# A change to a kernel

A Trainium2 kernel in raw Bass. Each change is traced through the code before it is run; then its result is given, and at the end why.

## The inputs

From the reference program:

~~~python
kernel_name = 'mk_conv_attn_hybrid_d2_conv_nhwc128_r4_942bb1'
~~~

The reference program's inputs, by name, type and shape:

~~~text
x: float32 [16, 56, 56, 32]
L0_conv_norm1_g: float32 [32]
L0_conv_norm1_b: float32 [32]
L0_conv_qkv_w: float32 [96, 32]
L0_conv_qkv_b: float32 [96]
L0_conv_out_w: float32 [32, 32]
L0_conv_out_b: float32 [32]
L0_conv_pe_table: float32 [4, 169]
L0_conv_norm2_g: float32 [32]
L0_conv_norm2_b: float32 [32]
L0_conv_mlp_w1: float32 [128, 32]
L0_conv_mlp_b1: float32 [128]
L0_conv_mlp_w2: float32 [32, 128]
L0_conv_mlp_b2: float32 [32]
L1_attn_Wq: float32 [32, 32]
L1_attn_bq: float32 [32]
L1_attn_Wk: float32 [32, 32]
L1_attn_bk: float32 [32]
L1_attn_Wv: float32 [32, 32]
L1_attn_bv: float32 [32]
L1_ffn_gate_w: float32 [16, 32]
L1_ffn_gate_b: float32 [16]
L1_ffn_weight1: float32 [16, 33, 128]
L1_ffn_weight2: float32 [16, 129, 32]
~~~

## The kernel

This version passes the check below. Parts that the changes do not touch are left out, as marked.

~~~python
from contextlib import ExitStack
import numpy as np
import concourse.bass as bass
from concourse import mybir
F32 = mybir.dt.float32
F16 = mybir.dt.float16
ALU = mybir.AluOpType
ACT = mybir.ActivationFunctionType
AX_X = mybir.AxisListType.X
B, H, W, C = 16, 56, 56, 32
S = H * W
WS, SHIFT, NH = 7, 3, 4
# ... lines 13 to 15 left out
GB = 4
G = B // GB
NC = H // WS
CT = WS * W
# ... lines 20 to 23 left out
T = 128
NT = -(-S // T)
TL = S - (NT - 1) * T
KN = 448
NK = S // KN
QC = 4 * T
NQ = -(-S // QC)
E, TOP, EH = 16, 8, 128
DEPTH = 4
LAG = 2
PB = 8
NEG = -3.0e38
FP = NK * NT
VS_GN = 2 * G
VS_REP = VS_GN + 2
VS_FOLD = VS_REP + 4
VS_BV = VS_FOLD + 1
VS_STAGE0 = VS_BV + 2
# ... lines 42 to 48 stand in the diff
def shape_constants():
    p = np.arange(128)
    c = np.zeros((128, NCONST), np.float32)
    def put(name, value):
        at, w = CONST[name]
        c[:, at:at + w] = value
    same = (p[:, None] // C == p[None, :] // C).astype(np.float32)
    put("ident", np.eye(128))
    put("negident", -np.eye(128))
    put("mean", same / C)
    put("center", np.eye(128) - same / C)
    pair, ch = np.meshgrid(np.arange(2), np.arange(C), indexing="ij")
    put("vhead", (ch // HD).reshape(1, -1) == 2 * pair.reshape(1, -1) + p[:, None] // 64)
# ... lines 62 to 68 stand in the diff
            mix[i, g * C + i], mix[C - 1, g * C + i] = 1, -1
        mix[C, g * C + C - 1] = 1
    put("vmix", mix)
    put("one", 1.0)
    put("eps", 1e-5)
    return c
def conv_attention_moe(nc, a, cst_d, out):
    ctx = ExitStack()
    with ctx:
# ... lines 78 to 105 left out
        wvo = sb("wvo", [128, C + 1])
# ... lines 107 to 112 left out
        tok = sb("tok", [128, B, NT, C])
# ... lines 114 to 116 left out
        ARENA = 22240
        arena = sb("arena", [128, ARENA])
        at = [0]
        def carve(n, parts=128):
            v = arena[0:parts, at[0]:at[0] + n]
            at[0] += n
            assert at[0] <= ARENA
            return v
# ... lines 125 to 145 left out
        rt = carve(CT)
        at[0] = 0
        xgr = [carve(S) for _ in range(2)]
        rgr = [carve(S) for _ in range(2)]
# ... lines 150 to 154 left out
        w1e = carve(E * EH, C + 1).rearrange("p (e h) -> p e h", e=E)
        w2e = carve(E * C).rearrange("p (e c) -> p e c", e=E)
        w2b = carve(E, C)
        ua = carve(QC)
# ... lines 159 to 162 left out
        lnv = carve(5 * NT).rearrange("p (i t) -> p i t", i=5)
        late_at = at[0]
        assert at[0] <= 6 * S
        at[0] = 6 * S
        vf = [carve(NT * C).rearrange("p (t n) -> p t n", t=NT) for _ in range(2)]
        mxp = carve(2 * (FP + 1)).rearrange("p (i n) -> p i n", i=2)
        half = sb("half", [128, NT])
        at[0] = 0
# ... lines 171 to 180 stand in the diff
        at[0] = late_at
        mk = [carve(S), lg[0]]
        pe_ = carve(S)
        assert late_at + S <= 6 * S + NT * C and NT * 128 <= 2 * S
        ps = ctx.enter_context(nc.psum_tensor("ps", [128, 8, 512], F32))
        def cv(name, parts=128, at_=0):
            o, w = CONST[name]
            return cst[at_:at_ + parts, o:o + w]
# ... lines 189 to 208 left out
        prep = {n: sem("prep_" + n) for n in ("load0", "load1", "proj", "hi", "lo", "xt", "xcopy", "rt", "rcopy", "ones", "stored_a", "stored_b")}
# ... lines 210 to 212 left out
        moe = {n: sem("moe_" + n) for n in (
            "xft", "xftc0", "xftc1", "logit", "logitc", "top", "neg", "repl", "exp", "rsum", "scale", "mk", "mt", "mtc", "ones",
            "pool", "poolc", "hid", "gelu", "out", "outc", "outt", "bdo", "scat", "add", "weights", "stored")}
# ... lines 216 to 218 left out
        out_d = out.rearrange("b h w c -> b (h w) c")
# ... lines 220 to 223 left out
        def tile_rows(t):
            return T if t < NT - 1 else TL
        def chunk_tiles(c):
# ... lines 227 to 232 stand in the diff
                steps2.append((c, [(t, 0), (t + 1, QC)], [(T, 0, 2, QC)]))
            steps2.append((c, [(NT - 1, 0)], [(TL, 0, 1, QC)]))
        per = QC // TL
        steps2.append((NQ - 1, [(t, TL * t) for t in range(2 * per)], [(T, 0, 2, QC)]))
        steps2.append((NQ - 1, [(t, TL * (t - 2 * per)) for t in range(2 * per, NT)], [(T, 0, 1, QC), (TL, 1, 1, TL)]))
        NSTEP = len(steps2)
        assert NT == 3 * per + 1 and NSTEP % DEPTH == 0
        first_of = [[x[0] for x in steps2].index(c) for c in range(NQ)]
# ... lines 241 to 264 left out
            part = range(jobs_until(x - 1) if x else 0, jobs_until(x))
            return [(j, *jobs[j]) for j in part if not (last and jobs[j][0])]
        MB = 4
# ... lines 268 to 274 stand in the diff
        assert all(x <= (first_of + [NSTEP])[c] - 1 for x, c in turn_at.items()) and len(turn_at) == NQ
        SB, AVB = 3, 3
        units, row_unit, NUNIT = [], {}, 0
        for x, (c, tiles, blocks) in enumerate(steps2):
            units.append([])
            for rows, bank, k, n in blocks:
                for m in range(bank, bank + k):
                    units[-1].append((NUNIT, m, rows, chunk_cols(c) if c < NQ - 1 else n,
                                      [(t, at_) for t, at_ in tiles if at_ // QC == m]))
                    NUNIT += 1
            if x in turn_at:
                row_unit[turn_at[x]] = NUNIT
# ... lines 287 to 289 left out
        def place_of(w, last):
            return w - int(last and w > row_unit[NQ])
        LN_AT = 24
# ... lines 293 to 298 stand in the diff
        @block.sync
        def _(sp):
            sp.dma_start(cst[:, :], cst_d).then_inc(s_cst, 16)
            count = [0]
            def load(dst, src):
                sp.dma_start(dst, src).then_inc(s_w, 16)
# ... lines 305 to 345 left out
            with sp.Fori(0, G) as g:
                with sp.Fori(0, NC) as c:
                    it = g * NC + c
                    sp.wait_ge(conv["rt"], it + 1)
                    sp.dma_start(xa_g[bass.ds(g, 1), :, bass.ds(c * CT, CT)].rearrange("o p n -> (o p) n"), xa[:, :])\
                      .then_inc(conv["stored"], 16)
                    sp.dma_start(res_g[bass.ds(g, 1), :, bass.ds(c * CT, CT)].rearrange("o p n -> (o p) n"), rt[:, :])\
                      .then_inc(conv["stored"], 16)
            sp.wait_ge(conv["stored"], 32 * G * NC)
            def load_group(g):
                sp.dma_start(xgr[g % 2], xa_g[g]).then_inc(prep[f"load{g % 2}"], 16)
                sp.dma_start(rgr[g % 2], res_g[g]).then_inc(prep[f"load{g % 2}"], 16)
# ... lines 358 to 361 left out
            def load_image(b, p, first=False):
                for k, rows in ((0, 0), (1, C), (0, 2 * C)):
                    src = qk_b[k, b] if isinstance(b, int) else qk_b[k, bass.ds(b, 1)].rearrange("o p n -> (o p) n")
                    sp.dma_start(q2[p][rows:rows + C, :], src).then_inc(att[f"load{p}"], 16)
                for k, rows in ((2, 0), (2, C), (3, 2 * C)):
                    src = qk_b[k, b] if isinstance(b, int) else qk_b[k, bass.ds(b, 1)].rearrange("o p n -> (o p) n")
                    sp.dma_start(k2[p][rows:rows + C, :], src).then_inc(att[f"load{p}"], 16)
                v = xf[:, :, b, :] if isinstance(b, int) else xf[:, :, bass.ds(b, 1), :].rearrange("p t o c -> p (t o) c")
                sp.dma_start(vf[p], v).then_inc(att[f"load{p}"], 16)
            for g in range(G):
                for a_, z, done in ((0, 4, "stored_a"), (4, NK, "stored_b")):
                    sp.wait_ge(prep["hi"], 2 * (NK * g + z))
                    sp.wait_ge(prep["lo"], 2 * (NK * g + z))
                    for k in range(4):
                        sp.dma_start(qk_g[k, g, :, KN * a_:KN * z], hl[:, k, KN * a_:KN * z]).then_inc(prep[done], 16)
                sp.wait_ge(prep["xt"], NK * (g + 1))
                sp.wait_ge(prep["rt"], NK * (g + 1))
                if g < G - 2:
                    load_group(g + 2)
                if g == G - 2:
# ... lines 382 to 384 left out
                    sp.wait_ge(prep["ones"], 3)
# ... lines 386 to 391 left out
            sp.dma_start(w1e, a["L1_ffn_weight1"].rearrange("e d h -> d e h")).then_inc(moe["weights"], 16)
            sp.dma_start(w2e, a["L1_ffn_weight2"][:, 0:EH, :].rearrange("e h o -> h e o")).then_inc(moe["weights"], 16)
            sp.dma_start(w2b, a["L1_ffn_weight2"][:, EH:EH + 1, :].rearrange("e h o -> (h o) e")).then_inc(moe["weights"], 16)
            with sp.Fori(1, B // 2) as i:
                sp.wait_ge(att["av"], (i * 2 - 1) * NSTEP)
# ... lines 397 to 411 stand in the diff
            pool.memset(wvb[:, :], 0.0).then_inc(s_clear, 1)
            pool.memset(half[:, :], -0.5).then_inc(s_clear, 1)
            pool.memset(tok[:, 0, :, :], 0.0).then_inc(s_clear, 1)
            pool.memset(tok[:, 1:B, NT - 1, :], 0.0).then_inc(s_clear, 1)
            pool.wait_ge(s_clear, 5)
            def subtract(v, u):
# ... lines 418 to 420 left out
                pool.tensor_tensor(s3, s3, mx[0:113, i, :].rearrange("p (m o) -> p m o", o=1)
                                   .broadcast_to([113, GB * NH, L]), ALU.subtract).then_inc(conv["sub"], 1)
            def probabilities(v, u):
                i = u % 2
                pool.wait_ge(conv["rsum"], v + 1)
                pool.tensor_tensor(pr[0:113, i, :].rearrange("p (m k) -> p m k", k=64)[:, :, 0:L],
                                   ex[0:113, i, :].rearrange("p (m k) -> p m k", k=L),
                                   mx[0:113, 2 + i, :].rearrange("p (m o) -> p m o", o=1)
                                   .broadcast_to([113, GB * NH, L]), ALU.mult).then_inc(conv["prob"], 1)
            def residual(n):
                pool.wait_ge(ln[2]["norm"], n + 1)
                if not (isinstance(n, int) and n == 0):
                    pool.wait_ge(conv["stored"], n * 32)
                pool.tensor_tensor(rt[:, :], t1[:, :], xa[:, :], ALU.add).then_inc(conv["rt"], 1)
# ... lines 435 to 460 left out
            pool.memset(xf[:, 0:NT - 1, :, C - 1:C], 1.0).then_inc(prep["ones"], 1)
            pool.wait_ge(prep["ones"], 1)
            pool.memset(xf[0:TL, NT - 1, :, C - 1:C], 1.0).then_inc(prep["ones"], 1)
            pool.wait_ge(prep["ones"], 2)
            pool.memset(xf[TL:T, NT - 1, :, :], 0.0).then_inc(prep["ones"], 1)
            pool.wait_ge(prep["ones"], 3)
            pool.wait_ge(prep["stored_a"], 64 * G)
            pool.wait_ge(prep["stored_b"], 64 * G)
            def tokens(b, p, c):
# ... lines 470 to 474 left out
                pool.wait_ge(att["o"], b * NQ + c + 1)
                pool.tensor_tensor(t, oa[0:rows, i, 0:k, :], t, ALU.add).then_inc(att["tok"], 1)
            def per_tile(v):
                return v.rearrange("p (t o) -> p t o", o=1).broadcast_to([128, NT, C])
            def center_slot(b):
# ... lines 480 to 485 left out
                pool.tensor_tensor(lnq[:, :, :], lnc[:, :, :], lnc[:, :, :], ALU.mult).then_inc(att["square"], 1)
            def normalize_slot(b, p=None):
# ... lines 488 to 493 left out
                pool.tensor_tensor(xf[:, :, bass.ds(k, 1), :].rearrange("p t o c -> p (t o) c"), lnc[:, :, :],
                                   per_tile(lnv[:, 4, :]), ALU.mult).then_inc(att["xf"], 1)
# ... lines 496 to 513 left out
            pool.wait_ge(att["var"], B + 1)
            pool.tensor_tensor(lnv[:, 4, :], lnv[:, 3, :], half[:, :], ALU.pow).then_inc(att["rstd"], 1)
        @block.scalar
        def _(act):
            tab = a["L0_conv_pe_table"].rearrange("h (y x) -> h y x", x=2 * WS - 1)
            act.wait_ge(s_clear, 2)
            for qy in range(WS):
                if qy < G:
# ... lines 522 to 525 left out
                    act.activation(xin2[:, g % 2], xin.rearrange("p b n c -> p n b c"), ACT.Copy).then_inc(s_xorder, 1)
# ... lines 527 to 566 left out
            def gelu(n, j):
# ... lines 568 to 635 left out
            def values_copy(g, n):
                j = 4 * (NK * g + n) + 1
                k, rows = len(chunk_tiles(n)), tile_rows(4 * n)
                act.wait_ge(prep["xt"], NK * g + n + 1)
                act.activation(xf[0:rows, 4 * n:4 * n + k, GB * g:GB * (g + 1), 0:C - 1],
                               ps[0:rows, j % 8, 0:128 * k].rearrange("p (t b c) -> p t b c", b=GB, c=C)[:, :, :, 0:C - 1],
                               ACT.Copy).then_inc(prep["xcopy"], 1)
# ... lines 643 to 647 left out
            def max_row(b, p, c, w):
                n = chunk_cols(c)
                act.wait_ge(att["mrow"], b * NQ + c + 1)
                act.activation(q2[p][96:97, QC * c:QC * c + n], ps[96:97, w % SB, 0:n], ACT.Copy).then_inc(att["exp"], 1)
            def sums_copy(b, c):
                n = chunk_cols(c)
                act.wait_ge(att["av"], b * NSTEP + last_of[c] + 1)
                act.activation(ua[:, 0:n], ps[:, AVB, 0:n], ACT.Copy).then_inc(att["acopy"], 1)
            def image_steps(b, p, first=False, last=False):
                for x in range(NSTEP):
                    if x >= DEPTH or not first:
                        act.wait_ge(att["av"], b * NSTEP + x - DEPTH + 1)
                    for w_, m, rows, n, _ in units[x]:
                        w = place_of(w_, last)
                        act.wait_ge(att["score2"], b * (NUNIT - NQ) + score_no(w_))
# ... lines 663 to 679 left out
            image_steps(B - 1, 1, last=True)
            for x in range(LAG + 1):
                for c, late in chunks_at(summed_at, x):
                    if late:
                        sums_copy(B - 1, c)
            def token_columns(o, n, gg):
                f = o * NX + n
# ... lines 687 to 693 stand in the diff
                act.wait_ge(moe["logit"], f + 1)
                act.activation(lg[o][:, QC * n:QC * n + chunk_cols(n)], ps[:, f % 3, 0:chunk_cols(n)], ACT.Identity,
                               bias=gateb[:, 0:1]).then_inc(moe["logitc"], 1)
            def token_exp(o):
                act.wait_ge(moe["neg"], o + 1)
                if o:
                    act.wait_ge(moe["mk"], 2)
# ... lines 701 to 707 left out
            def weights_copy(o):
                for n in range(NX):
                    k, rows = len(chunk_tiles(n)), tile_rows(4 * n)
                    act.wait_ge(moe["mt"], NX * o + n + 1)
                    if o and n == 0:
                        act.wait_ge(moe["pool"], 1)
                    act.activation(mt[0:rows, 4 * n:4 * n + k, :].rearrange("p t n -> p (t n)"), ps[0:rows, n % 4, 0:128 * k],
# ... lines 715 to 731 stand in the diff
                    logits_copy(0, n - 1)
            logits_copy(0, NX - 1)
            for n in range(NX):
# ... lines 735 to 741 left out
                    logits_copy(1, n - 1)
            logits_copy(1, NX - 1)
            weights_copy(0)
# ... lines 745 to 754 stand in the diff
            def step(ins, wait=True):
                steps[0] += 1
                ins.then_inc(s_vec, 1)
                if wait:
                    dve.wait_ge(s_vec, steps[0])
            def bcast(v, n):
                return v.rearrange("p (o c) -> p o c", o=1).broadcast_to([v.shape[0], n, v.shape[1]])
# ... lines 762 to 777 left out
            dve.wait_ge(s_w, 16 * weights)
# ... lines 779 to 815 left out
            dve.tensor_scalar(bv[:, SQM:SQM + 2], cv("even2"), float(HD) ** -0.5, None, ALU.mult)
# ... lines 817 to 820 left out
            dve.tensor_scalar(bv[:, BQM:BQM + 2], cv("even2"), bv[:, 16:17], None, ALU.mult)
            dve.tensor_scalar(bv[:, BKH:BKH + NH], cv("head4"), bv[:, BK:BK + 1], None, ALU.mult)
# ... lines 823 to 832 left out
            def group_norm(n):
# ... lines 834 to 837 left out
                src = image(g, c * WS, WS)
# ... lines 839 to 841 left out
            def bias_and_max(v, u):
                i = u % 2
                dve.wait_ge(conv["score"], v + 1)
                dve.tensor_tensor(sc[0:113, i, :].rearrange("p (b j n) -> p b j n", b=2, j=2),
                                  ps[0:113, 0:2, 0:2 * NH * L].rearrange("p b (j n) -> p b j n", j=2),
                                  relb[0:113, :, :].rearrange("p (b j h) k -> p b j (h k)", b=1, j=1)
                                  .broadcast_to([113, 2, 2, NH * L]), ALU.add).then_inc(conv["bias"], 1)
# ... lines 849 to 863 left out
            def values_copy(v, u):
                dve.wait_ge(conv["vprod"], v + 1)
                dve.tensor_tensor(vs[0:113, u % 2, :].rearrange("p (m a c) -> p m a c", a=2, c=C),
# ... lines 867 to 869 left out
                                  .broadcast_to([113, 2 * GB, 2, C]), ALU.mult).then_inc(conv["vcopy"], 1)
            def normalize(n, k, bank, dst):
                dve.wait_ge(ln[k]["rstd"], n + 1)
                src = ps[:, bank, 0:CT]
# ... lines 874 to 886 left out
                    last = dve.tensor_scalar(kz[:, h, :], ps[:, ZB, 0:CT], cv("head4")[:, h:h + 1],
                                             bv[:, BKH + h:BKH + h + 1], ALU.mult, ALU.add)
# ... lines 889 to 954 left out
            def low_part(g, n, i):
# ... lines 956 to 959 left out
                dve.scalar_tensor_tensor(hl[:, 2 * i + 1, KN * n:KN * n + KN], ps[:, j % 8, 0:KN], bqk[:, i:i + 1],
                                         hl[:, 2 * i, KN * n:KN * n + KN], ALU.add, ALU.subtract).then_inc(prep["lo"], 1)
            def residual_copy(g, n):
                j = 4 * (NK * g + n) + 3
                k, rows = len(chunk_tiles(n)), tile_rows(4 * n)
                dve.wait_ge(prep["rt"], NK * g + n + 1)
                src = ps[0:rows, j % 8, 0:128 * k].rearrange("p (t b c) -> p b t c", b=GB, c=C)
# ... lines 967 to 969 left out
                else:
                    dve.tensor_copy(tok[0:rows, GB * g + 1:B, 4 * n:4 * n + k, :], src[:, 0:GB - 1])
                    dve.tensor_copy(tok[0:rows, 0:1, 4 * n:4 * n + k, :], src[:, GB - 1:GB]).then_inc(prep["rcopy"], 1)
# ... lines 973 to 980 left out
            def consume(b, p, u, j, done):
# ... lines 982 to 985 left out
                dve.wait_ge(att["score1"], done)
# ... lines 987 to 989 left out
                if u == last_pair(c):
                    k, rows = len(chunk_tiles(c)), tile_rows(4 * c)
                    dve.wait_ge(att["ring"], done)
# ... lines 993 to 996 left out
            def weighted(b, p, c):
# ... lines 998 to 1000 left out
                dve.wait_ge(att["out"], b * NQ + c + 1)
                if not (isinstance(b, int) and b == 0 and c < 2):
                    dve.wait_ge(att["tok"], b * NQ + c - 1)
                dve.reciprocal(rden[0:rows, 0:k], o4[:, :, C]).then_inc(att["rden"], 1)
                dve.wait_ge(att["rden"], b * NQ + c + 1)
                rd = rden[0:rows, 0:k].rearrange("p (t o) -> p t o", o=1).broadcast_to([rows, k, C])
                dve.tensor_tensor(oa[0:rows, i, 0:k, :], o4[:, :, 0:C], rd, ALU.mult).then_inc(att["o"], 1)
            def sum_slot(b):
                k = 0 if isinstance(b, int) and b == B else b
                tb = tok[:, bass.ds(k, 1), :, :].rearrange("p o t c -> p (o t) c")
                if not (isinstance(b, int) and b == 0):
                    dve.wait_ge(att["tok"], b * NQ)
                    dve.wait_ge(att["xf"], b)
                dve.tensor_reduce(lnv[:, 0, :], tb, AX_X, ALU.add).then_inc(att["sum"], 1)
            def mean_slot(b):
                dve.wait_ge(att["sum"], b + 1)
                dve.tensor_scalar(lnv[:, 1, :], lnv[:, 0, :], 1.0 / C, None, ALU.mult).then_inc(att["mean"], 1)
            def square_sum(b):
                dve.wait_ge(att["square"], b + 1)
                dve.tensor_reduce(lnv[:, 2, :], lnq[:, :, :], AX_X, ALU.add).then_inc(att["ss"], 1)
            def variance_slot(b):
                dve.wait_ge(att["ss"], b + 1)
                dve.tensor_scalar(lnv[:, 3, :], lnv[:, 2, :], 1.0 / C, 1e-5, ALU.mult, ALU.add).then_inc(att["var"], 1)
# ... lines 1024 to 1046 left out
            image_steps(B - 1, 1, last=True)
            for x in range(LAG + 3):
                for c, late in chunks_at(over_at, x):
                    if late:
                        weighted(B - 1, 1, c)
            def token_columns(n):
# ... lines 1053 to 1059 stand in the diff
            def center_last():
                dve.wait_ge(att["mean"], B + 1)
                dve.tensor_tensor(lnc[:, :, :], tok[:, 0, :, :], per_tile(lnv[:, 1, :]), ALU.subtract).then_inc(att["diff"], 1)
            def square_last():
                dve.wait_ge(att["diff"], B + 1)
                dve.tensor_tensor(lnq[:, :, :], lnc[:, :, :], lnc[:, :, :], ALU.mult).then_inc(att["square"], 1)
            def normalize_last():
                dve.wait_ge(att["rstd"], 1)
                dve.tensor_tensor(xf[:, :, 0, :], lnc[:, :, :], per_tile(lnv[:, 4, :]), ALU.mult).then_inc(att["xf"], 1)
            def top_tokens(o):
                dve.wait_ge(moe["logitc"], NX * (o + 1))
                dve.max(m8[:, o, :], lg[o][:, :]).then_inc(moe["top"], 1)
                dve.wait_ge(moe["top"], o + 1)
                dve.tensor_scalar(st[:, o, 0:1], m8[:, o, 0:1], -1.0, None, ALU.mult).then_inc(moe["neg"], 1)
                dve.match_replace(mk[o][:, :], m8[:, o, :], lg[o][:, :], NEG).then_inc(moe["repl"], 1)
                dve.wait_ge(moe["exp"], o + 1)
                dve.reciprocal(st[:, o, 2:3], st[:, o, 1:2]).then_inc(moe["rsum"], 1)
                dve.wait_ge(moe["repl"], o + 1)
                for z in range(2):
                    w = slice(MH * z, MH * z + MH)
# ... lines 1080 to 1109 stand in the diff
            sum_slot(B)
            mean_slot(B)
            token_columns(2)
# ... lines 1113 to 1116 left out
            square_sum(B)
            variance_slot(B)
            token_columns(5)
            token_columns(6)
# ... lines 1121 to 1132 stand in the diff
                return cv("ident", n)[:, 0:n]
            pe.wait_ge(s_cst, 16)
            for g in range(G):
# ... lines 1136 to 1148 left out
            pe.transpose(ps[:, 6, 0:C], w2raw[:, :], ident(C)).then_inc(s_wt, 1)
# ... lines 1150 to 1156 left out
            pe.matmul(ps[:, 4, 3:4], cv("center"), pv[:, OB:OB + 1], start=False, stop=True).then_inc(s_wb, 1)
            pe.wait_ge(s_vec, VS_STAGE0)
            pe.wait_ge(s_clear, 5)
            def variance(n, k):
                pe.wait_ge(ln[k]["square"], n + 1)
                pe.matmul(ps[:, ZB, 0:CT], cv("mean"), sq[:, :], start=True, stop=True).then_inc(ln[k]["var"], 1)
# ... lines 1163 to 1219 left out
            def hidden(n, j):
                pe.wait_ge(ln[1]["norm"], n + 1)
                if j in (1, 2):
                    pe.wait_ge(conv["gelu"], n * GB + j)
                pe.matmul(ps[:, (XB, XB, XB, YB)[j], 0:CT], w1f[:, j, :], xn2[:, :], start=True, stop=True)\
                  .then_inc(conv["hid"], 1)
            def mlp_out(n):
                for j in range(GB):
                    pe.wait_ge(conv["gelu"], n * GB + j + 1)
                    last = pe.matmul(ps[C * j:C * (j + 1), ZB, 0:CT], w2t[:, :], gh[:, j, :], start=True, stop=True)
                last.then_inc(conv["y"], 1)
            def center_window(n):
                pe.wait_ge(conv["xg"], n + 1)
                pe.matmul(ps[:, YB, 0:CT], cv("center"), xg[:, :], start=True, stop=True).then_inc(ln[0]["center"], 1)
            def center_sum(n):
                pe.wait_ge(conv["t1"], n + 1)
                pe.matmul(ps[:, YB, 0:CT], cv("center"), t1[:, :], start=True, stop=True).then_inc(ln[2]["center"], 1)
# ... lines 1237 to 1324 left out
            def produce(b, p, u, j, done):
                if not (isinstance(done, int) and done <= 0):
                    pe.wait_ge(att["ring"], done)
# ... lines 1328 to 1335 left out
            def max_row(b, p, c, w, done=0):
                pe.wait_ge(att["maxall"], b * NQ + c + 1)
                if not (isinstance(done, int) and done <= 0):
                    pe.wait_ge(att["exp"], done)
# ... lines 1340 to 1345 left out
            def second_pass(b, p, x, last_image):
# ... lines 1347 to 1351 left out
                for w, m, rows, n, mine in units[x]:
                    k = place_of(w, last_image)
                    bank, done = turn(k, 1 if isinstance(b, int) and b == 0 else NUNIT, SB)
                    if not (isinstance(b, int) and 1 + b * NUNIT + done <= 0):
                        pe.wait_ge(att["exp"], 1 + b * NUNIT + done)
# ... lines 1357 to 1364 left out
            def key_sums(b, p, x, last_image=False):
# ... lines 1366 to 1368 left out
                if x == first_of[c] and not (isinstance(b, int) and b == 0 and c == 0):
                    pe.wait_ge(att["o"], b * NQ + c)
                for t, at_ in tiles:
                    parts = 4 if t == NT - 1 and n == QC else 1
                    w = n // parts
                    for h in range(parts):
                        g = h if parts > 1 else t % 4
                        last = pe.matmul(ps[C * g:C * (g + 1), AVB, w * h:w * h + w], vf[p][:, t, :],
                                         pk[:, x % DEPTH, at_ + w * h:at_ + w * h + w],
                                         start=(t < 4), stop=(t >= NT - 4), skip_group_check=True)
                last.then_inc(att["av"], 1)
            def out_values(b, c):
# ... lines 1381 to 1387 stand in the diff
                for c, late in chunks_at(out_at, x):
                    if not (late and first):
                        out_values(b - late, c)
                for y in sums_at(x):
                    if y >= 0:
                        key_sums(b, p, y, last)
                    elif not first:
                        key_sums(b - 1, 1 - p, y + NSTEP)
            def image_steps(b, p, first=False, last=False):
                for x in range(NSTEP):
# ... lines 1398 to 1404 left out
                    if x in turn_at and not (last and turn_at[x] == NQ):
                        c = turn_at[x]
                        bank, done = turn(row_unit[c], 1 if isinstance(b, int) and b == 0 else NUNIT, SB)
# ... lines 1408 to 1412 left out
            def free_bank(j):
# ... lines 1414 to 1418 left out
                elif i == 3:
                    pe.wait_ge(prep["rcopy"], n + 1)
                else:
                    pe.wait_ge(prep["lo"], 2 * n + i // 2 + 1)
            def project_group(g, n, i):
                j = 4 * (NK * g + n) + 2 * i
# ... lines 1425 to 1444 stand in the diff
                produce(0, 0, u, u, u - 1)
            max_row(0, 0, 0, 0)
            image_steps(0, 0, first=True)
            with pe.Fori(0, B // 2 - 1) as i:
                image_steps(i * 2 + 1, 1)
                image_steps(i * 2 + 2, 0)
            image_steps(B - 1, 1, last=True)
# ... lines 1452 to 1458 left out
            def token_columns(o, n):
                f = o * NX + n
                for gg in range(2):
                    if f >= 2:
                        pe.wait_ge(moe[f"xftc{gg}"], f - 1)
# ... lines 1464 to 1468 left out
                    last.then_inc(moe["xft"], 1)
            def logits(o, n):
                f = o * NX + n
                for gg in range(2):
                    pe.wait_ge(moe[f"xftc{gg}"], f + 1)
# ... lines 1474 to 1480 left out
            def weight_rows(o):
                pe.wait_ge(moe["mk"], 2 * o + 2)
                for n in range(NX):
                    if o == 0 and n == 0:
                        pe.wait_ge(moe["logitc"], 2 * NX)
                    if NX * o + n >= 4:
                        pe.wait_ge(moe["mtc"], NX * o + n - 3 if n >= 4 else NX * o)
# ... lines 1488 to 1494 stand in the diff
                if o:
                    pe.wait_ge(moe["poolc"], 1)
                for gg in range(2):
                    for t in range(NT):
                        rows = tile_rows(t)
                        for j in range(GB):
                            b = GB * gg + j
                            last = pe.matmul(ps[C * j:C * j + C, 7, E * gg:E * gg + E], xf[0:rows, t, half_slot(o, b), :],
# ... lines 1503 to 1545 stand in the diff
                for n in range(NX):
                    token_columns(o, n)
# ... lines 1548 to 1569 stand in the diff
        "L1_ffn_gate_w", "L1_ffn_gate_b", "L1_ffn_weight1", "L1_ffn_weight2"]
def kernel(**inputs):
    import concourse.bacc as _bacc
    from concourse.bass_utils import run_bass_kernel_spmd as _run
# ... lines 1574 to 1585 left out
~~~

## The check

Each version is built for the chip and then run in the instruction-level simulator with its race detector on. The run must end, and the outputs must be finite and agree with the reference within bounds. A version can fail by a data race, a semaphore race, a deadlock, NaN or inf, wrong values, a read of memory that it has not written, or a refusal by the build. The simulator fills memory that was never written with NaN and refuses most reads of bytes that still belong to an earlier tile. The race detector takes semaphore waits and drains, with what follows from them, as order. Queue order serves between TensorE's matmuls and transposes, except in the row-tile case below; on another engine it does not order a compute instruction's write after an earlier compute instruction's read, whatever the distance. It also counts as data races, when nothing orders them, two engines on one PSUM bank and 32-partition quadrant, reads included; two matmuls from different row tiles of one tiling mode into one bank and quadrant; and two Pool instructions in which different Q7 cores both read or both write the same 16 partitions, the cores being counted from each operand's start partition. A wait on an engine's compute instruction covers its earlier compute instructions. Most reads of SBUF or PSUM bytes last written under another tensor's name are refused, padding included.

## Change 1, to the kernel above

~~~diff
--- before.py
+++ after.py
@@ -42,7 +42,7 @@
 CONST = {}
 _at = 0
 for _n, _w in (("ident", 128), ("negident", 128), ("center", 128), ("mean", 128), ("vhead", 2 * C), ("blk4", GB),
-               ("head4", NH), ("even2", 2), ("par16", 2), ("vmix", 128), ("one", 8), ("eps", 1)):
+               ("head4", NH), ("even2", 2), ("blk8", PB), ("vmix", 128), ("one", 8), ("eps", 1)):
     CONST[_n] = (_at, _w)
     _at += _w
 NCONST = _at
@@ -62,7 +62,7 @@
     put("blk4", p[:, None] // C == np.arange(GB)[None, :])
     put("head4", (p[:, None] % C) // HD == np.arange(NH)[None, :])
     put("even2", p[:, None] // C % 2 == np.arange(2)[None, :])
-    put("par16", p[:, None] // E % 2 == np.arange(2)[None, :])
+    put("blk8", p[:, None] // E == np.arange(PB)[None, :])
     mix = np.zeros((128, 128))
     for g in range(128 // C):
         for i in range(C - 1):
@@ -171,10 +171,10 @@
         xft = arena[:, 0:3 * 2 * QC].rearrange("p (i g n) -> p i g n", i=3, g=2)
         mt = carve(NT * 128).rearrange("p (t n) -> p t n", t=NT)
         lg = [carve(S) for _ in range(2)]
-        pooled = carve(E * PB, C + 1).rearrange("p (e b) -> p e b", e=E)
-        eh = carve(E * PB)
-        eo = carve(E * PB, C)
-        bdo = carve(2 * C).rearrange("p (b c) -> p b c", b=2)
+        pooled = carve(E * B, C + 1).rearrange("p (e b) -> p e b", e=E)
+        eh = carve(E * B)
+        eo = carve(E * B, C)
+        bdo = arena[:, 0:2 * PB * C].rearrange("p (o b c) -> p o b c", o=2, b=PB)
         m8 = carve(16).rearrange("p (i n) -> p i n", i=2)
         st = carve(8).rearrange("p (i n) -> p i n", i=2)
         assert at[0] <= 2 * S + DEPTH * 2 * QC
@@ -227,6 +227,12 @@
             return range(4 * c, min(4 * c + 4, NT))
         def chunk_cols(c):
             return min(QC, S - QC * c)
+        def row_cols(t):
+            return slice(QC * (t // 4) + t % 4, QC * (t // 4) + QC, 4) if t < NT - 1 else slice(S - TL, S)
+        def in_order(v, n):
+            return v.rearrange("p (i q) -> p q i", i=4) if n == QC else v
+        def as_rows(v, n):
+            return v.rearrange("p (q i) -> p q i", i=4) if n == QC else v
         steps2 = []
         for c in range(NQ - 1):
             for t in range(0, NT - 1, 2):
@@ -268,7 +274,7 @@
         def turn(j, total, banks):
             m = j % banks
             return m, (j - banks + 1 if j >= banks else -((total - 1 - m) % banks))
-        turn_at, TURN = {}, 1
+        turn_at, TURN = {}, 3
         for c in range(1, NQ + 1):
             need = jobs.index((0, last_pair(c)) if c < NQ else (1, last_pair(0))) + 1
             turn_at[min(x for x in range(NSTEP) if jobs_until(x) >= need) + TURN] = c
@@ -293,6 +299,7 @@
         NX = -(-NT // 4)
         HALVES = (1, 0)
         MH = S // 2
+        NP2 = -(-NT // 2)
         def half_slot(o, b):
             return PB * HALVES[o] + b
         weights = 5 + 2 + 9 + GB - 1 + 1 + 4 * GB + 2 + PB
@@ -397,15 +404,21 @@
                 load_image(i * 2, 0)
                 sp.wait_ge(att["av"], i * 2 * NSTEP)
                 load_image(i * 2 + 1, 1)
+            stores = [0]
+            def store(dst, src):
+                sp.dma_start(dst, src).then_inc(moe["stored"], 16)
+                stores[0] += 1
             for o in range(2):
-                for r in range(PB // 2):
-                    sp.wait_ge(moe["add"], 16 * o + 4 * r + 4)
-                    for k in range(half_slot(o, 2 * r), half_slot(o, 2 * r) + 2):
-                        b = (k - 1) % B
-                        sp.dma_start(out_d[b, 0:(NT - 1) * T, :].rearrange("(t p) c -> p t c", p=T), tok[:, k, 0:NT - 1, :])\
-                          .then_inc(moe["stored"], 16)
-                        sp.dma_start(out_d[b, (NT - 1) * T:S, :], tok[0:TL, k, NT - 1, :]).then_inc(moe["stored"], 16)
-            sp.wait_ge(moe["stored"], 32 * B)
+                runs = [(PB - 1, PB, PB)] if HALVES[o] else [(B - 1, 0, 1), (0, 1, PB - 1)]
+                for c in range(NQ):
+                    sp.wait_ge(moe["add"], NP2 * o + min(2 * c + 2, NP2))
+                    for b, k, n in runs:
+                        if c < NQ - 1:
+                            store(out_d[b:b + n, QC * c:QC * (c + 1), :].rearrange("b (p i) c -> p b (i c)", i=4),
+                                  tok[:, k:k + n, 4 * c:4 * c + 4, :].rearrange("p b t c -> p b (t c)"))
+                        else:
+                            store(out_d[b:b + n, QC * c:S, :].rearrange("b p c -> p b c"), tok[0:TL, k:k + n, NT - 1, :])
+            sp.wait_ge(moe["stored"], 16 * stores[0])
         @block.gpsimd
         def _(pool):
             pool.memset(relr[:, :, :], 0.0).then_inc(s_clear, 1)
@@ -687,7 +700,8 @@
                 act.wait_ge(moe["xft"], 2 * f + gg + 1)
                 if f >= 3:
                     act.wait_ge(moe["logit"], f - 2)
-                act.activation(xft[:, f % 3, gg, 0:chunk_cols(n)], ps[:, 4 + 2 * (f % 2) + gg, 0:chunk_cols(n)], ACT.Copy)\
+                act.activation(as_rows(xft[:, f % 3, gg, 0:chunk_cols(n)], chunk_cols(n)),
+                               in_order(ps[:, 4 + 2 * (f % 2) + gg, 0:chunk_cols(n)], chunk_cols(n)), ACT.Copy)\
                    .then_inc(moe[f"xftc{gg}"], 1)
             def logits_copy(o, n):
                 f = o * NX + n
@@ -715,17 +729,13 @@
                                    ACT.Copy).then_inc(moe["mtc"], 1)
             def pooled_copy(o):
                 act.wait_ge(moe["pool"], o + 1)
-                if o:
-                    act.wait_ge(moe["hid"], 1)
                 for j in range(GB):
-                    last = act.activation(pooled[0:C, :, :].rearrange("p e (g j) -> p j g e", j=GB)[:, j],
+                    last = act.activation(pooled[0:C, :, PB * o:PB * o + PB].rearrange("p e (g j) -> p j g e", j=GB)[:, j],
                                           ps[C * j:C * j + C, 7, 0:2 * E].rearrange("p (g e) -> p g e", g=2), ACT.Copy)
                 last.then_inc(moe["poolc"], 1)
-            def expert_gelu(o):
-                act.wait_ge(moe["hid"], o + 1)
-                if o:
-                    act.wait_ge(moe["out"], 1)
-                act.activation(eh[:, :], ps[:, 4, 0:E * PB], ACT.Gelu).then_inc(moe["gelu"], 1)
+            def expert_gelu():
+                act.wait_ge(moe["hid"], 1)
+                act.activation(eh[:, :], ps[:, 4, 0:E * B], ACT.Gelu).then_inc(moe["gelu"], 1)
             for n in range(NX):
                 token_columns(0, n, 0)
                 if n:
@@ -745,10 +755,9 @@
             token_exp(1)
             token_scale(1)
             pooled_copy(0)
-            expert_gelu(0)
             weights_copy(1)
             pooled_copy(1)
-            expert_gelu(1)
+            expert_gelu()
         @block.vector
         def _(dve):
             steps = [0]
@@ -1053,7 +1062,8 @@
                 dve.wait_ge(moe["xft"], 2 * n + 2)
                 if n >= 3:
                     dve.wait_ge(moe["logit"], n - 2)
-                dve.tensor_copy(xft[:, n % 3, 1, 0:chunk_cols(n)], ps[:, 4 + 2 * (n % 2) + 1, 0:chunk_cols(n)])\
+                dve.tensor_copy(as_rows(xft[:, n % 3, 1, 0:chunk_cols(n)], chunk_cols(n)),
+                                in_order(ps[:, 4 + 2 * (n % 2) + 1, 0:chunk_cols(n)], chunk_cols(n)))\
                    .then_inc(moe["xftc1"], 1)
             def per_tile(v):
                 return v.rearrange("p (t o) -> p t o", o=1).broadcast_to([128, NT, C])
@@ -1080,30 +1090,25 @@
                     dve.wait_ge(moe["scale"], 2 * o + z + 1)
                     dve.scalar_tensor_tensor(mk[o][:, w], mk[o][:, w], NEG, pe_[:, w], ALU.is_equal, ALU.mult)\
                        .then_inc(moe["mk"], 1)
-            def expert_out(o):
-                dve.wait_ge(moe["out"], o + 1)
-                if o:
-                    dve.wait_ge(moe["outt"], 1)
-                else:
-                    dve.wait_ge(moe["weights"], 48)
-                dve.tensor_tensor(eo[:, :].rearrange("p (b e) -> p b e", b=PB),
-                                  ps[0:C, 5, 0:E * PB].rearrange("p (e b) -> p b e", e=E),
-                                  w2b[:, :].rearrange("p (b e) -> p b e", b=1).broadcast_to([C, PB, E]), ALU.add)\
+            def expert_out():
+                dve.wait_ge(moe["out"], 1)
+                dve.wait_ge(moe["weights"], 48)
+                dve.tensor_tensor(eo[:, :].rearrange("p (b e) -> p b e", b=B),
+                                  ps[0:C, 5, 0:E * B].rearrange("p (e b) -> p b e", e=E),
+                                  w2b[:, :].rearrange("p (b e) -> p b e", b=1).broadcast_to([C, B, E]), ALU.add)\
                    .then_inc(moe["outc"], 1)
-                dve.wait_ge(moe["outt"], o + 1)
-                if o:
-                    dve.wait_ge(moe["scat"], 16)
-                dve.tensor_tensor(bdo[:, :, :], bcast(ps[:, 6, 0:C], 2),
-                                  cv("par16").rearrange("p (b o) -> p b o", o=1).broadcast_to([128, 2, C]), ALU.mult)\
-                   .then_inc(moe["bdo"], 1)
-            def add_pair(o, r):
-                k = half_slot(o, 2 * r)
-                for tg in range(4):
-                    n, rows = min(8, NT - 8 * tg), tile_rows(8 * tg)
-                    dve.wait_ge(moe["scat"], 16 * o + 4 * r + tg + 1)
-                    v = tok[0:rows, k:k + 2, 8 * tg:8 * tg + n, :]
-                    dve.tensor_tensor(v, v, ps[0:rows, tg, 0:2 * C * n].rearrange("p (t b c) -> p b t c", b=2, c=C), ALU.add)\
-                       .then_inc(moe["add"], 1)
+                dve.wait_ge(moe["outt"], 1)
+                for o in range(2):
+                    dve.tensor_tensor(bdo[:, o, :, :], bcast(ps[:, 6, C * o:C * o + C], PB),
+                                      cv("blk8").rearrange("p (b o) -> p b o", o=1).broadcast_to([128, PB, C]), ALU.mult)\
+                       .then_inc(moe["bdo"], 1)
+            def add_tiles(o, j):
+                k = half_slot(o, 0)
+                n, rows = min(2, NT - 2 * j), tile_rows(2 * j)
+                dve.wait_ge(moe["scat"], NP2 * o + j + 1)
+                v = tok[0:rows, k:k + PB, 2 * j:2 * j + n, :]
+                dve.tensor_tensor(v, v, ps[0:rows, j % 4, 0:PB * C * n].rearrange("p (t b c) -> p b t c", b=PB, c=C), ALU.add)\
+                   .then_inc(moe["add"], 1)
             token_columns(0)
             dve.memset(pooled[C:C + 1, :, :], 1.0).then_inc(moe["ones"], 1)
             token_columns(1)
@@ -1121,12 +1126,10 @@
             normalize_last()
             top_tokens(0)
             top_tokens(1)
-            expert_out(0)
-            for r in range(4):
-                add_pair(0, r)
-            expert_out(1)
-            for r in range(4):
-                add_pair(1, r)
+            expert_out()
+            for o in range(2):
+                for j in range(NP2):
+                    add_tiles(o, j)
         @block.tensor
         def _(pe):
             def ident(n):
@@ -1381,7 +1384,7 @@
                 pe.wait_ge(att["acopy"], b * NQ + c + 1)
                 for q in chunk_tiles(c):
                     rows, i = tile_rows(q), q % 4
-                    last = pe.matmul(ps[0:rows, AVB, (C + 1) * i:(C + 1) * (i + 1)], ua[:, T * i:T * i + rows], wvo[:, :],
+                    last = pe.matmul(ps[0:rows, AVB, (C + 1) * i:(C + 1) * (i + 1)], ua[:, slice(i, QC, 4) if rows == T else slice(0, rows)], wvo[:, :],
                                      start=True, stop=True)
                 last.then_inc(att["out"], 1)
             def step_rest(b, p, x, first, last):
@@ -1425,20 +1428,22 @@
                 free_bank(j)
                 pe.matmul(ps[:, j % 8, 0:KN], wqk[:, i, :], xgr[g % 2][:, KN * n:KN * n + KN], start=True, stop=True)\
                   .then_inc(prep["proj"], 1)
-            def tokens_of(src, g, n, i, done):
+            def tokens_of(src, g, n, i, done, columns):
                 j = 4 * (NK * g + n) + i
                 free_bank(j)
                 for t in chunk_tiles(n):
                     rows = tile_rows(t)
-                    last = pe.transpose(ps[0:rows, j % 8, T * (t % 4):T * (t % 4) + 128], src[:, T * t:T * t + rows], ident(128))
+                    last = pe.transpose(ps[0:rows, j % 8, T * (t % 4):T * (t % 4) + 128], src[:, columns(t)], ident(128))
                 last.then_inc(done, 1)
+            def tile_cols(t):
+                return slice(T * t, T * t + tile_rows(t))
             for g in range(G):
                 pe.wait_ge(prep[f"load{g % 2}"], 32 * (g // 2 + 1))
                 for n in range(NK):
                     project_group(g, n, 0)
-                    tokens_of(xgr[g % 2], g, n, 1, prep["xt"])
+                    tokens_of(xgr[g % 2], g, n, 1, prep["xt"], tile_cols)
                     project_group(g, n, 1)
-                    tokens_of(rgr[g % 2], g, n, 3, prep["rt"])
+                    tokens_of(rgr[g % 2], g, n, 3, prep["rt"], row_cols)
             pe.wait_ge(s_clear2, 1)
             pe.wait_ge(prep["xcopy"], NK * G)
             for u in range(AHEAD):
@@ -1488,7 +1493,7 @@
                     for t in chunk_tiles(n):
                         rows = tile_rows(t)
                         last = pe.transpose(ps[0:rows, n % 4, 128 * (t % 4):128 * (t % 4) + 128],
-                                            mk[o][:, T * t:T * t + rows], ident(128))
+                                            mk[o][:, row_cols(t)], ident(128))
                     last.then_inc(moe["mt"], 1)
             def pool_tokens(o):
                 pe.wait_ge(moe["mtc"], NX * (o + 1))
@@ -1503,43 +1508,33 @@
                                              mt[0:rows, t, E * b:E * b + E], start=(t == 0), stop=(t == NT - 1),
                                              skip_group_check=True)
                 last.then_inc(moe["pool"], 1)
-            def expert_hidden(o):
-                pe.wait_ge(moe["poolc"], o + 1)
-                if o:
-                    pe.wait_ge(moe["gelu"], 1)
-                else:
-                    pe.wait_ge(moe["weights"], 48)
-                    pe.wait_ge(moe["ones"], 1)
+            def expert_hidden():
+                pe.wait_ge(moe["poolc"], 2)
+                pe.wait_ge(moe["weights"], 48)
+                pe.wait_ge(moe["ones"], 1)
                 for e in range(E):
-                    last = pe.matmul(ps[:, 4, PB * e:PB * (e + 1)], w1e[:, e, :], pooled[:, e, :], start=True, stop=True)
+                    last = pe.matmul(ps[:, 4, B * e:B * (e + 1)], w1e[:, e, :], pooled[:, e, :], start=True, stop=True)
                 last.then_inc(moe["hid"], 1)
-            def expert_out(o):
-                pe.wait_ge(moe["gelu"], o + 1)
-                if o:
-                    pe.wait_ge(moe["outc"], 1)
+            def expert_out():
+                pe.wait_ge(moe["gelu"], 1)
                 for e in range(E):
-                    last = pe.matmul(ps[0:C, 5, PB * e:PB * (e + 1)], w2e[:, e, :], eh[:, PB * e:PB * (e + 1)], start=True,
+                    last = pe.matmul(ps[0:C, 5, B * e:B * (e + 1)], w2e[:, e, :], eh[:, B * e:B * (e + 1)], start=True,
                                      stop=True)
                 last.then_inc(moe["out"], 1)
-            def out_rows(o):
-                pe.wait_ge(moe["outc"], o + 1)
-                if o:
-                    pe.wait_ge(moe["bdo"], 1)
-                pe.transpose(ps[:, 6, 0:C], eo[:, :], ident(C)).then_inc(moe["outt"], 1)
-            def scatter_pair(o, r):
-                if r == 0:
+                pe.wait_ge(moe["outc"], 1)
+                for o in range(2):
+                    last = pe.transpose(ps[:, 6, C * o:C * o + C], eo[:, 128 * o:128 * o + 128], ident(C))
+                last.then_inc(moe["outt"], 1)
+            def scatter(o, j):
+                if j == 0:
                     pe.wait_ge(moe["bdo"], o + 1)
-                for tg in range(4):
-                    if o or r:
-                        pe.wait_ge(moe["add"], 16 * o + 4 * r + tg - 3)
-                    elif tg == 0:
-                        pe.wait_ge(moe["mtc"], 2 * NX)
-                    for t in range(8 * tg, min(8 * tg + 8, NT)):
-                        rows = tile_rows(t)
-                        last = pe.matmul(ps[0:rows, tg, 2 * C * (t % 8):2 * C * (t % 8 + 1)],
-                                         mk[o][C * r:C * r + C, T * t:T * t + rows],
-                                         bdo[C * r:C * r + C, :, :].rearrange("p b c -> p (b c)"), start=True, stop=True)
-                    last.then_inc(moe["scat"], 1)
+                if NP2 * o + j >= 4:
+                    pe.wait_ge(moe["add"], NP2 * o + j - 3)
+                for t in range(2 * j, min(2 * j + 2, NT)):
+                    rows = tile_rows(t)
+                    last = pe.matmul(ps[0:rows, j % 4, PB * C * (t % 2):PB * C * (t % 2 + 1)], mk[o][:, row_cols(t)],
+                                     bdo[:, o, :, :].rearrange("p b c -> p (b c)"), start=True, stop=True)
+                last.then_inc(moe["scat"], 1)
             for o in range(2):
                 if o:
                     pe.wait_ge(att["xf"], B + 1)
@@ -1548,22 +1543,14 @@
                     if n:
                         logits(o, n - 1)
                 logits(o, NX - 1)
-            weight_rows(0)
-            pool_tokens(0)
-            expert_hidden(0)
-            expert_out(0)
-            out_rows(0)
-            weight_rows(1)
-            scatter_pair(0, 0)
-            pool_tokens(1)
-            scatter_pair(0, 1)
-            expert_hidden(1)
-            scatter_pair(0, 2)
-            expert_out(1)
-            scatter_pair(0, 3)
-            out_rows(1)
-            for r in range(4):
-                scatter_pair(1, r)
+            for o in range(2):
+                weight_rows(o)
+                pool_tokens(o)
+            expert_hidden()
+            expert_out()
+            for o in range(2):
+                for j in range(NP2):
+                    scatter(o, j)
 _INS = ["x", "L0_conv_norm1_g", "L0_conv_norm1_b", "L0_conv_qkv_w", "L0_conv_qkv_b", "L0_conv_out_w", "L0_conv_out_b",
         "L0_conv_pe_table", "L0_conv_norm2_g", "L0_conv_norm2_b", "L0_conv_mlp_w1", "L0_conv_mlp_b1", "L0_conv_mlp_w2",
         "L0_conv_mlp_b2", "L1_attn_Wq", "L1_attn_bq", "L1_attn_Wk", "L1_attn_bk", "L1_attn_Wv", "L1_attn_bv",
~~~

### Trace

1. The diff, in order.
- Constants: `par16` (2 wide) becomes `blk8` (8 wide). `NCONST` grows by 6.
- Arena: `pooled`, `eh` and `eo` go to 256 columns. `bdo` becomes `arena[:, 0:512]`.
- Helpers `row_cols`, `in_order`, `as_rows`; `TURN` 1 to 3; `NP2 = 13`.
- sync: stores go per chunk and wait on `moe["add"]`.
- scalar: reordered `xft` copy; `pooled_copy` writes half `o`; one `expert_gelu`.
- vector: the same reordered copy; one `expert_out`; two `bdo` products; `add_tiles(o, j)`.
- tensor: `out_values` reads `ua` with step 4. Residual transposes, weight rows and scatter use `row_cols`. There is one `expert_hidden` and one `expert_out`, and `scatter(o, j)` uses banks `j % 4`.

2. Constants. `p // E == arange(8)` with E = 16 marks the image of row 16b+e. `cv("blk8")` views as [128, 8, 1] and broadcasts to [128, 8, 32]. No printed use of `par16` remains.

3. Arena size. `mt` is 3200, two `lg` bring it to 9472, `pooled` 9728, `eh` 9984, `eo` 10240, `m8` and `st` 10264. The assert allows 6272 + 4096 = 10368 elements. Its headroom is 104 elements, 416 bytes, so it holds.

4. Does `bdo` on columns 0:512 overwrite live `mt`? `mt` is carved at 0, so the bytes are shared. The last readers are the matmuls of `pool_tokens(1)`. PE then runs `expert_hidden` and `expert_out`, and the vector engine writes `bdo` only after `dve.wait_ge(moe["outt"], 1)`. The Trainium skill (the TensorE page) has matmuls complete in program order, so that wait covers the `mt` reads. The scalar writes of `mt` were waited for through `mtc` 14. Closed.

5. Token order. For t = 5, `row_cols` gives slice(513, 1024, 4), 128 columns; t = 23 gives slice(2563, 3072, 4); t = 24 gives 3072:3136, 64 columns. The residual goes into `tok` at [p, slot, 4c+i] as token 512c+4p+i. `out_values` takes `ua` at i, i+4, ..., which is the same token; its last chunk uses 0:64. Key values in `vf` come from `tile_cols` order, which fits score tiles in natural order.

6. Does normalised `xf`, now in row order, spoil top-k? Transposes put token 4q+i at PSUM column 128i+q. `in_order` reads [p, q, i] and `as_rows` writes column 4q+i, so `xft`, `lg` and `mk` are natural. `weight_rows` then takes `row_cols`, so `mt` matches `xf`. Both the 512 and the 64 column cases agree in shape.

7. Experts. `pooled_copy(o)` writes columns 8o to 8o+7 of each expert, halves disjoint, after `moe["pool"]` ≥ o+1. PE's second pooling waits `poolc` ≥ 1 before reusing bank 7. `expert_hidden` waits `poolc` 2, weights 48 and ones 1, and writes 256 columns of bank 4. The `ones` row at partition 32 covers all 256 columns. `eo` index b·16+e with b = 8o+b' splits at 128o, which matches the rows of `mk[o]`. Banks 4 to 6 were freed by the `xftc` waits inside `logits`.

8. Can the reordering of experts deadlock? Scalar runs `pooled_copy(0)`, `weights_copy(1)`, `pooled_copy(1)`, gelu. PE runs `weight_rows(1)`, which needs `mtc` 7 and `mk` 4, both made before. `pool_tokens(1)` needs `mtc` 14 and `poolc` 1. The vector engine passes `top_tokens(1)` first, then waits `out`, `outt`. No cycle appears in the printed order.

9. `TURN` = 3. The assert on `turn_at` and the job schedule depend on `jobs_until`, whose lines are left out. Here NSTEP = 6·13 + 2 = 80 and `first_of` is 13c; whether x + 3 stays below the bound cannot be traced from the printed lines.

10. Scatter, first trips. For o = 0, j = 0..3, banks 0 to 3 are written with no wait on `add`. Their former contents, the weight rows, were read by scalar before `mtc` 14, for which PE waited in `pool_tokens(1)`. j = 4 writes bank 0 and waits `add` ≥ 1, the add of j = 0. j = 11 writes bank 3 and waits `add` ≥ 8, the add of j = 7. j = 12 (tile 24 only, 64 rows, columns 0:256) writes bank 0 and waits `add` ≥ 9, the add of j = 8. All of these fit.

11. Does the rotation survive the change of half? The bank is `j % 4`, while the wait is on `NP2 * o + j - 3`, a count that runs on. At o = 1, j = 0 the running index is 13 and the bank is 0 again. The wait is `add` ≥ 10, which covers adds of indices 0 to 9. Bank 0 was last written by index 12, whose read is the 13th add. The other wait, `pe.wait_ge(moe["bdo"], 2)`, was met before, since both `bdo` products precede every `add_tiles`.

12. Does something on the vector side order them? `add_tiles(0, 12)` waits `scat` ≥ 13, which only says that index 12 was written. It reads `ps[0:64, 0, 0:256]` after the adds of 10 and 11. PE needs only the 10th add to issue index 13 into `ps[0:128, 0, 0:512]`, columns 0:256 first. Nothing makes that matmul wait for the 11th, 12th or 13th add. The write and the read share bytes, bank 0 and quadrants 0 and 1. The PSUM page of the Trainium skill also calls a TensorE write beside a VectorE read in one bank and quadrant a collision.

13. The other trips after the turn. Index 14, bank 1, waits `add` 11; last use was index 9, covered. Index 15, bank 2, waits 12; last use 10, covered. Index 16, bank 3, waits 13; last use 11, covered. Index 17, bank 0, waits 14, the add of index 13. So only index 13 is loose, on every run.

14. Stores. For o = 0, slots 8 to 15 go to images 7 to 14. For o = 1, slot 0 goes to 15 and slots 1 to 7 to 0 to 6. Chunk c waits 13·o + min(2c+2, 13), enough for tiles 4c to 4c+3. The DRAM view "b (p i) c -> p b (i c)" matches row order. The final wait is 16·21.

15. Weighing. The certain fault is the scatter into bank 0 at o = 1, j = 0, unordered against the vector read of index 12. It would also spoil tile 24, but the missing order is met first. The assert of step 9 is the only earlier risk, and no printed line shows it failing. The forecast is a data race on PSUM bank 0.

Verdict before the run: it fails with a data race (chance of passing: 4 in 100).

### Result

The version failed with a data race.

~~~text
PsumBankConflict: PSUM bank conflict (core 0): DVE READ(ps) and the earlier PE WRITE(ps) both use PSUM bank 0, partitions 0-31, and nothing orders them: the earlier instruction is PE instruction #15661 and engine DVE is only synchronized with PE instructions through #15659.
Prior Instruction I-14361 :  PE Matmult out=[dt.float32@ps_set+256:[[4096, 128], [1, 256]]] in=[dt.float32@arena_set+256:[[22240, 128], [1, 256]], dt.float32@arena_set+3201:[[22240, 128], [4, 128]]] start_tensor_calc=True stop_tensor_calc=True tile_size=(128, 128) tile_position=(0, 0)  update:S[moe_scat]++1
Current Instruction I-6861 : DVE TensorTensor wait:S[moe_scat]>=13 out=[dt.float32@tok_set+7168:[[12800, 64], [800, 8], [1, 32]]] in=[dt.float32@tok_set+7168:[[12800, 64], [800, 8], [1, 32]], dt.float32@ps_set:[[4096, 64], [1, 256]]] op=AluOpType.add  update:S[moe_add]++1
~~~

## Trying a fix

Steps 11 and 12 found this. #15659 is the matmul of index 12; #15661, reading `mk[1]` at 3201, is tile 1 of index 13, still in bank 0. `j % 4` restarts there while `NP2 * o + j - 3` runs on. Writer and reader must both rotate by the running index.

~~~diff
--- before.py
+++ after.py
@@ -1108,5 +1108,5 @@
                 dve.wait_ge(moe["scat"], NP2 * o + j + 1)
                 v = tok[0:rows, k:k + PB, 2 * j:2 * j + n, :]
-                dve.tensor_tensor(v, v, ps[0:rows, j % 4, 0:PB * C * n].rearrange("p (t b c) -> p b t c", b=PB, c=C), ALU.add)\
+                dve.tensor_tensor(v, v, ps[0:rows, (NP2 * o + j) % 4, 0:PB * C * n].rearrange("p (t b c) -> p b t c", b=PB, c=C), ALU.add)\
                    .then_inc(moe["add"], 1)
             token_columns(0)
@@ -1533,5 +1533,5 @@
                 for t in range(2 * j, min(2 * j + 2, NT)):
                     rows = tile_rows(t)
-                    last = pe.matmul(ps[0:rows, j % 4, PB * C * (t % 2):PB * C * (t % 2 + 1)], mk[o][:, row_cols(t)],
+                    last = pe.matmul(ps[0:rows, (NP2 * o + j) % 4, PB * C * (t % 2):PB * C * (t % 2 + 1)], mk[o][:, row_cols(t)],
                                      bdo[:, o, :, :].rearrange("p b c -> p (b c)"), start=True, stop=True)
                 last.then_inc(moe["scat"], 1)
~~~

Index 13 now takes bank 1, last used by index 9, whose add is the 10th; its wait is for exactly 10. Every later index likewise reuses the bank of the index four before it, and both engines name the same bank. Counts and space are unchanged, and indices 0 to 12 keep their banks. What remains is a value or store fault hidden behind the race; the traced token order and store count of 21 speak against one. Chance of passing: 90 in 100.

The patched version passed the check.

The run confirms that both halves now rotate in step and that the values agree; it did not test the patched version on a chip. The patch cures the fault and gives up no overlap or part of the change. The two lines were tested only together. Keeping `j % 4` and waiting for `add` ≥ 13 at o = 1, j = 0 would also order the reuse, at the price of overlap.

## Why change 1 failed

A wait for `NP2 * o + j - 3` adds covers only the groups at least four back, so it guards a bank only if the bank's last use lies that far back. The old form had 16 groups per half with bank `tg`; 16 is a multiple of 4, so count and bank stayed in step, and `NP2` = 13 broke that. On a chip, the Trainium skill's PSUM page says such an overlap raises `PSUM_COLLISION` and spoils reads, and tile 24's sums may be overwritten. Not run on a chip.

The trace in hindsight. The forecast was right, and steps 11 and 12 decided it. The columns 0:256 that step 12 names as written first belong to the tile-0 matmul of index 13; the message names the tile-1 matmul of the same index, whose columns are disjoint from those read but lie in the same bank and quadrants.

Step 8 is false where it says `weight_rows(1)` "needs `mtc` 7 and `mk` 4, both made before". For n = 4, 5 and 6 the waits are `mtc` 8, 9 and 10, supplied by `weights_copy(1)` while PE runs. Its finding of no cycle stands.

Step 9 rested on left-out lines; the result shows that the `turn_at` assert held. The pass of the patched version settles the doubts about token order, arena and experts for this check.

To carry over. When a ring of banks or other slots is run through an outer loop, check that each wait reaches the last use of the slot it guards. Where the wait counts back a fixed four uses on a carried-on count, a per-loop `j % 4` stays in step with it only if the trip count is a multiple of 4; otherwise the slot must follow the running index or the wait must be raised. Trace the first trips after the outer loop turns.
